# A change to a kernel

A Trainium2 kernel in raw Bass. Each change is traced through the code before it is run; then its result is given, and at the end why.

## The kernel

This version passes the check below. Parts that the changes do not touch are left out, as marked.

~~~python
from contextlib import ExitStack
import concourse.bass as bass
from concourse import mybir
P = 128
D = 256
DC = D // P
EPS = 1e-5
F32 = mybir.dt.float32
F32R = mybir.dt.float32r
BF16 = mybir.dt.bfloat16
U32 = mybir.dt.uint32
ALU = mybir.AluOpType
ACT = mybir.ActivationFunctionType
AX_X = mybir.AxisListType.X
class Scope:
    def __init__(self, nc, ctx, stage):
        self.nc, self.ctx, self.stage = nc, ctx, stage
# ... lines 18 to 23 left out
    def sb(self, name, shape, dt=F32):
        return self.ctx.enter_context(self.nc.sbuf_tensor(f"{self.stage}_{name}", shape, dt))
    def ps(self, name, shape, dt=F32):
        return self.ctx.enter_context(self.nc.psum_tensor(f"{self.stage}_{name}", shape, dt))
    def sem(self, name):
        self.sems.append(self.nc.alloc_semaphore(name=f"{self.stage}_{name}"))
        return self.sems[-1]
BLOCK = 512
BLOCKS = 23
CONSTANTS = ("ident", "cols", "iota")
# ... lines 34 to 82 left out
def stage_norm(nc, core, stage, x1, x2, weights):
    T, x = core["T"], core["x"]
    RING = 4
    G = T // RING
    with ExitStack() as ctx:
        s = Scope(nc, ctx, stage)
# ... lines 89 to 96 left out
        def _(sp):
            for n, (dst, src, _, _) in enumerate(weights):
                sp.dma_start(dst[:, :], src).then_inc(weights_in[n], 16)
# ... lines 100 to 106 left out
        def tiles(eng, step):
            for k in range(RING):
                step(0, k, "first")
# ... lines 110 to 136 left out
        def _(pe):
            def transposes(t, k):
                pe.wait_ge(xn_ready, t + 1)
                for c in range(DC):
                    mm = pe.transpose(tr[k][:, c, :], xn[:, k, c * P:(c + 1) * P], core["ident"][:, :])
# ... lines 142 to 150 left out
def stage_route(nc, core, stage, x1, x2, xn, route, router, weights, load=None):
    T, x = core["T"], core["x"]
    RING = 4
    G = T // RING
    E = router["E"]
    with ExitStack() as ctx:
        s = Scope(nc, ctx, stage)
# ... lines 158 to 175 left out
        before = s.sb("before", [P, P])
# ... lines 177 to 179 left out
        slot = s.sb("slot", [P, 2, T])
        many = s.sb("many", [P, E, E])
        fills, base = s.sb("fills", [P, E]), s.sb("base", [P, E])
        ends = [s.sb(f"ends{k}", [P, 2 * E]) for k in range(2)]
# ... lines 184 to 201 left out
        def _(sp):
# ... lines 203 to 207 left out
            for n, (dst, src, _, _) in enumerate(weights):
                sp.dma_start(dst[:, :], src).then_inc(weights_in[n], 16)
# ... lines 210 to 216 left out
        def _(pool):
            for k in range(2):
                pool.memset(run[k][:, 0:T, :], 0.0).then_inc(cleared, 1)
                pool.memset(ends[k][:, 0:E], 0.0).then_inc(cleared, 1)
# ... lines 221 to 229 left out
        def _(dve):
# ... lines 231 to 291 left out
            dve.tensor_reduce(ends[0][:, E:2 * E], many[:, :, :], AX_X, ALU.add).then_inc(sstep, 1)
            n += 2
            for k, shift in enumerate((1, 2, 4)):
                a, b = ends[k % 2], ends[(k + 1) % 2]
# ... lines 296 to 299 left out
            dve.tensor_scalar(base[:, :], ends[1][:, E - 1:2 * E - 1], float(BLOCK), None, ALU.mult).then_inc(sstep, 1)
            dve.tensor_tensor(passed[:, :, :], iota[:, 0:BLOCKS].unsqueeze(2).broadcast_to([P, BLOCKS, E]),
                              ends[1][:, E:2 * E].unsqueeze(1).broadcast_to([P, BLOCKS, E]), ALU.is_ge).then_inc(sstep, 1)
# ... lines 303 to 311 left out
            for k in range(2):
                dve.tensor_reduce(slot[:, k, :], pick[:, k, :, :], AX_X, ALU.add).then_inc(sstep, 1)
            dve.tensor_copy(route["expert"][:, :], expert[:, 1, :]).then_inc(sstep, 1)
            dve.wait_ge(sstep, n + 10)
            dve.tensor_copy(route["slot"][:, :, :], slot[:, :, :]).then_inc(sstep, 1)
# ... lines 317 to 334 left out
        def _(pe):
            def transposes(t):
                pe.wait_ge(xn_ready, t + 1)
                for c in range(DC):
                    mm = pe.transpose(tr[t % RING][:, c, :], xn[:, t, c * P:(c + 1) * P], core["ident"][:, :])
# ... lines 340 to 347 left out
            def turn(n):
                for j in range(RING):
                    mm = pe.matmul(lgp[:, n * RING + j, :], lgT[:, j * P:(j + 1) * P], core["ident"][0:E, 0:E], start=True, stop=True)
                mm.then_inc(turned, 1)
# ... lines 352 to 356 left out
            for t in range(T):
# ... lines 358 to 360 left out
                if t % RING == RING - 1:
                    logits(t // RING)
                    if t >= RING:
                        pe.wait_ge(lgT_done, t // RING)
                        turn(t // RING - 1)
            pe.wait_ge(lgT_done, G)
            turn(G - 1)
# ... lines 368 to 374 left out
def stage_experts(nc, core, stage, x1, x2, xn, route, first_up, first_dn, up_dram, dn_dram, NE, gather):
    T, x = core["T"], core["x"]
    F = up_dram.shape[2] // DC
    FT = F // P
    TT = BLOCK // P
    G = T // TT
    N = BLOCK
    slots_x, slots_y = route["slots_x"], route["slots_y"]
    with ExitStack() as ctx:
        s = Scope(nc, ctx, stage)
# ... lines 385 to 431 left out
        def _(pool):
            for t in range(T):
                for k in range(2):
                    at = bass.IndirectOffsetOnAxis(ap=route["slot"][:, k, t:t + 1], axis=0)
                    pool.indirect_dma_start(slots_x[:, :], at, xn[:, t, :], None).then_inc(scattered, 16)
# ... lines 437 to 451 left out
            for t in range(T if gather else 0):
                if t >= RING:
                    pool.wait_ge(added, t - RING + 1)
                for k in range(2):
                    at = bass.IndirectOffsetOnAxis(ap=route["slot"][:, k, t:t + 1], axis=0)
                    pool.indirect_dma_start(y_in[t % RING][:, k, :], None, slots_y[:, :], at).then_inc(y_got[t % RING], 16)
        @block.tensor
        def _(pe):
            def ups(n, parts, first):
                for f in range(FT):
                    if not first:
# ... lines 463 to 475 left out
            def downs(n, first):
                for f in range(FT - 1):
                    pe.wait_ge(h_split, n * FT + f + 1)
                    for u in range(2):
                        if f == 0 and not first:
# ... lines 481 to 489 left out
            def transposes(j, k):
# ... lines 491 to 493 left out
                for c in range(DC):
                    for t in range(TT):
                        mm = pe.transpose(tr[c][:, t * P:(t + 1) * P], xr[k][:, t, c * P:(c + 1) * P], core["ident"][:, :])
                mm.then_inc(tr_done, 1)
            for g in range(G):
                at = slice(g * N, (g + 1) * N)
                v1, v2 = ([v[:, c, at] for c in range(DC)] for v in (x1, x2))
# ... lines 501 to 514 left out
        def _(act):
            def silus(n, first):
                for f in range(FT):
                    act.wait_ge(hp_ready, n * FT + f + 1)
                    if not first:
# ... lines 520 to 572 left out
def stage_spikes(nc, core, stage, x1, x2, fc, pj, out_dram=None):
    T, x = core["T"], core["x"]
    STEPS, BETA, THRESHOLD = 5, 0.9, 1.0
    F = fc[0].shape[1] // DC
    FT = F // P
    HT = 4
    TT = 4
    G = T // TT
    N = TT * P
    L = 2 + 3 * (STEPS - 1)
    with ExitStack() as ctx:
        s = Scope(nc, ctx, stage)
# ... lines 585 to 604 left out
        def _(pe):
            with pe.Fori(0, G) as g:
                for half in range(FT // HT):
                    for f in range(HT):
# ... lines 609 to 611 left out
                        for w, v in ((fc1, x1), (fc1, x2), (fc2, x1)):
                            for c in range(DC):
                                at = c * F + (half * HT + f) * P
                                mm = pe.matmul(hp[f][:, :], w[:, at:at + P], v[:, c, bass.ts(g, N)],
# ... lines 616 to 618 left out
                    for f in range(HT):
# ... lines 620 to 622 left out
                        at = (half * HT + f) * D
                        for t in range(TT):
                            for k, (a, b) in enumerate(((h1, pj1), (h1, pj2), (h2, pj1))):
                                mm = pe.matmul(yp[:, t, 0:D], a[:, f, t * P:(t + 1) * P], b[:, at:at + D],
# ... lines 627 to 630 left out
        def _(act):
            act.sem_inc(act_done, HT)
            act.sem_inc(relu_done, 2)
            act.sem_inc(y_ready, 1)
# ... lines 635 to 666 left out
        def _(dve):
            dve.sem_inc(h_split, HT)
            dve.sem_inc(h_used, HT)
            dve.sem_inc(y_free, 1)
            def first(g):
# ... lines 672 to 687 left out
            chain = [first]
            for k in range(1, STEPS):
                chain += [decay(y if k == 1 else mem), reset(y if k == 1 else mem), count]
            chain.append(add_to_x)
            def neuron_steps(g, todo):
# ... lines 693 to 696 left out
                if L - 1 in todo:
                    dve.wait_ge(neuron, g * L + L)
                    dve.sem_inc(y_free, 1)
            with dve.Fori(0, G) as i:
                neuron_steps(i, range(L))
def wait_if(eng, sem, value):
    if not isinstance(value, int) or value > 0:
        eng.wait_ge(sem, value)
def stage_linear_attention(nc, core, stage, ins, slots_y, slot, share):
# ... lines 706 to 709 left out
    with ExitStack() as ctx:
        s = Scope(nc, ctx, stage)
        RING, PART, AHEAD = 8, 4, 6
# ... lines 713 to 731 left out
        o, sq, on, oT = s.sb("o", [P, 2, D]), s.sb("sq", [P, 2, D]), s.sb("on", [P, 2, D]), s.sb("oT", [P, DC, P])
# ... lines 733 to 744 left out
        names = ("xn_ready", "tr_done", "xT_done", "q_ready", "k_ready", "v_ready", "q_done", "k_done", "v_done",
                 "kt_ready", "kt_done", "a_ready", "masked", "o_ready", "o_done", "sq_done", "S_done", "ss_done",
# ... lines 747 to 758 left out
        def _(sp):
            for dst, src in ((w_nat[0], ins["lwq"]), (w_nat[1], ins["lwk"]), (wv, ins["lwv"]), (wo_raw, ins["lwo"])):
                sp.dma_start(dst[:, :, :], src.rearrange("p (c n) -> p c n", c=DC)).then_inc(w_in, 16)
            for dst, src in ((b_raw[0], ins["lbq"]), (b_raw[1], ins["lbk"]), (rms, ins["lrms"]), (keep, ins["keep_kq"])):
                sp.dma_start(dst[:, :], src).then_inc(w_in, 16)
# ... lines 764 to 770 left out
        def _(pool):
            pool.memset(half_neg[:, :], -0.5).then_inc(half_set, 1)
            pool.wait_ge(half_set, 1)
            def gather(t):
                if t >= RING:
                    pool.wait_ge(added, t - RING + 1)
                for k in range(2):
                    at = bass.IndirectOffsetOnAxis(ap=slot[:, k, t:t + 1], axis=0)
                    pool.indirect_dma_start(y_in[t % RING][:, k, :], None, slots_y[:, :], at).then_inc(y_got[t % RING], 16)
            def part_rstd(q):
                at = slice(q * PART, (q + 1) * PART)
                pool.wait_ge(var_done, q + 1)
                pool.tensor_tensor(ln["rstd"][:, at], var[:, at], half_neg[:, 0:PART], ALU.pow).then_inc(rstd_done, 1)
# ... lines 784 to 795 left out
        def _(pe):
            pe.wait_ge(w_in, 16 * 8)
            pe.wait_ge(fm_in, 16 * 2 * 4)
            for n, dst in enumerate((qp, kp)):
                for c in range(DC):
                    for j in range(DC):
                        mm = pe.matmul(dst[:, c * DC + j, :], w_nat[n][:, j, c * P:(c + 1) * P], blocks[n][:, :],
# ... lines 803 to 805 left out
            def x_transposes(t, k):
                pe.wait_ge(m["xn_ready"], t + 1)
                wait_if(pe, m["v_done"], t)
                for c in range(DC):
                    mm = pe.transpose(trp[:, c, :], xn[:, k, c * P:(c + 1) * P], core["ident"][:, :])
                mm.then_inc(m["tr_done"], 1)
            def qk(t, k):
                pe.wait_ge(m["xT_done"], t + 1)
                for n, (dst, read, ready) in enumerate(((qp, "q_done", "q_ready"), (kp, "k_done", "k_ready"))):
                    wait_if(pe, m[read], t)
                    wf = w_feat[n][:, :, :, :, :].rearrange("p c h s e -> p c (h s e)")
                    for f in range(NP):
                        for c in range(DC):
                            mm = pe.matmul(dst[:, f, :], wf[:, c, f * P:(f + 1) * P], xT[:, k, c, :],
# ... lines 820 to 825 left out
            def k_transposes(t, k):
                pe.wait_ge(m["k_done"], t + 1)
                pe.wait_ge(m["S_done"], t * 2 + 2)
                for f in range(NP):
                    mm = pe.transpose(ktp[:, f, :], kf[:, k, f, :], core["ident"][:, :])
                mm.then_inc(m["kt_ready"], 1)
            def inside(t, k):
# ... lines 833 to 835 left out
                for f in range(NP):
                    for odd in range(2):
                        r = slice(DF * odd, DF * odd + DF)
                        mm = pe.matmul(ap[odd][:, f, :], kf[r, k, f, :], qf[r, k, f, :], start=True, stop=True)
                        if f == NP - 1:
                            mm.then_inc(m["a_ready"], 1)
# ... lines 842 to 857 left out
            def o_transposes(t, k):
                pe.wait_ge(m["on_done"], t + 1)
                wait_if(pe, m["x_done"], t)
                for c in range(DC):
                    mm = pe.transpose(oTp[:, c, :], on[:, k, c * P:(c + 1) * P], core["ident"][:, :])
# ... lines 863 to 872 left out
            def step(t, k, has_next, _):
                if has_next:
                    x_transposes(t + 1, 1 - k)
                inside(t, k)
                if has_next:
                    qk(t + 1, 1 - k)
                first = isinstance(t, int) and t == 0
                if not first:
                    o_transposes(t - 1, 1 - k)
                if has_next:
                    values(t + 1, 1 - k)
                outputs(t, k)
                if not first:
                    project(t - 1)
                if has_next:
# ... lines 888 to 892 left out
        def _(act):
# ... lines 894 to 919 left out
            def step(t, k, has_next, _):
                if has_next:
                    front(t + 1, 1 - k)
                o_out(t, k)
                if has_next:
# ... lines 925 to 927 left out
        def _(dve):
# ... lines 929 to 931 left out
            dve.sem_inc(m["S_done"], 1)
# ... lines 933 to 944 left out
            def part_var(q):
                at = slice(q * PART, (q + 1) * PART)
                mean_sum, mean_diff, dev_sum, diff_sq = (tmp[:, n, at] for n in range(4))
                dve.wait_ge(raw_done, (q + 1) * PART)
                dve.tensor_tensor(mean_sum, raw[:, at, 1], raw[:, at, 4], ALU.add).then_inc(ln_step, 1)
                dve.tensor_tensor(mean_diff, raw[:, at, 1], raw[:, at, 4], ALU.subtract).then_inc(ln_step, 1)
                dve.tensor_tensor(dev_sum, raw[:, at, 2], raw[:, at, 5], ALU.add).then_inc(ln_step, 1)
                dve.wait_ge(ln_step, 6 * q + 3)
                dve.tensor_scalar(ln["mean"][:, at], mean_sum, 0.5, None, ALU.mult).then_inc(ln_step, 1)
# ... lines 954 to 957 left out
                dve.tensor_tensor(var[:, at], dev_sum, diff_sq, ALU.add).then_inc(var_done, 1)
# ... lines 959 to 975 left out
            def mask(t, k):
                wait_if(dve, m["o_ready"], t - 1)
                for half in range(2):
                    dve.wait_ge(m["a_ready"], t * 2 + half + 1)
# ... lines 980 to 1005 left out
            def step(t, k, has_next, has_two):
                first = isinstance(t, int) and t == 0
# ... lines 1008 to 1010 left out
                if not first:
                    oT_out(t - 1)
                if has_next:
                    v_out(t + 1, 1 - k)
                add_S(t)
                if not first:
# ... lines 1017 to 1025 left out
def stage_softmax_attention(nc, core, stage, ins):
# ... lines 1027 to 1029 left out
    qk_parts = nc.dram_tensor(f"{stage}_qk_parts", (2, 2, H * HD, Tok), F32, kind="Internal").ap()
    with ExitStack() as ctx:
        s = Scope(nc, ctx, stage)
        o_all = s.sb("o_all", [P, T, H, HD])
        with ExitStack() as mid:
            sv = Scope(nc, mid, f"{stage}v")
            v = sv.sb("v", [P, T, H, HD])
            softmax_project(nc, core, f"{stage}p", ins, qk_parts, v, H, HD)
            softmax_heads(nc, core, f"{stage}h", ins, qk_parts, v, o_all, H, HD)
        softmax_output(nc, core, f"{stage}o", ins, o_all, H, HD)
def softmax_project(nc, core, stage, ins, qk_parts, v, H, HD):
    T, x = core["T"], core["x"]
    TT = 4
    G = T // TT
    N = TT * P
    with ExitStack() as ctx:
        s = Scope(nc, ctx, stage)
# ... lines 1047 to 1059 left out
        def groups(eng, step):
            step(0, 0, "first")
# ... lines 1062 to 1066 left out
        def _(sp):
            sp.dma_start(w[:, :, :], ins["swqvk"].rearrange("p (c n) -> p c n", c=DC)).then_inc(w_in, 16)
            with sp.Fori(0, G) as g:
                for j in range(4):
                    sp.wait_ge(m["part2"], g * 4 + (j + 1))
                    dst = qk_parts[j // 2, :, (j % 2) * P:(j % 2 + 1) * P, bass.ts(g, N)]
                    sp.dma_start(dst.rearrange("a p n -> p a n"), parts[j][:, :, :].bitcast(F32)).then_inc(stored[j], 16)
# ... lines 1074 to 1076 left out
        def _(pe):
            pe.wait_ge(w_in, 16)
            def transposes(t, k):
                pe.wait_ge(m["xn_ready"], t + 1)
                wait_if(pe, m["xT_done"], t - 1)
                for c in range(DC):
                    mm = pe.transpose(trp[k][:, c, :], xn[:, k, c * P:(c + 1) * P], core["ident"][:, :])
# ... lines 1084 to 1119 left out
                    wait_if(act, stored[j], g * 16)
                    act.activation(parts[j][:, 0, :], qp[j][:, :], ACT.Copy).then_inc(m["part1"], 1)
                    if position != "last":
                        xT_out(g * TT + (TT + j), j % 2, 1 - k, j)
            groups(act, step)
        @block.vector
        def _(dve):
            dve_stats(dve, x, T, ln)
            def normalise(t, k):
                wait_if(dve, m["tr_done"], t - 1)
                dve_normalise(dve, xn[:, k, :], x, ln, t).then_inc(m["xn_ready"], 1)
            for t in range(TT):
                normalise(t, t % 2)
            def step(g, k, position):
                if position != "last":
                    normalise(g * TT + TT, 0)
                for j in range(4):
                    n = g * 4 + j
                    dve.wait_ge(m["part1"], n + 1)
                    dve.tensor_tensor(parts[j][:, 1, :], qp[j][:, :], parts[j][:, 0, :].bitcast(F32),
                                      ALU.subtract).then_inc(m["part2"], 1)
                    if position != "last" and j < TT - 1:
                        normalise(g * TT + (TT + j + 1), (j + 1) % 2)
                for j in range(TT):
                    t = g * TT + j
                    dve.wait_ge(m["v_ready"], t + 1)
                    dve.tensor_copy(v[:, t, :, :], vp[j % 2][:, :, :]).then_inc(m["v_done"], 1)
            groups(dve, step)
def heads_plan(G, TG, LAG, LEAD):
    steps = [(g, kt) for g in range(G) for kt in range(TG * (g + 1))]
    NS, N = len(steps), TG * P
    tiles = [(t, c) for t in range(TG * G) for c in range(t // TG + 1)]
    ends = {g: max(i for i, s in enumerate(steps) if s[0] == g) for g in range(G)}
    full = 65 + 2 * N / 0.96
    def columns(g, kt):
        return N - max(0, kt - TG * g) * P
    def width(t, c):
        return min(N, (t + 1) * P - c * N)
    def reduce_cost(t, c):
        return 65 + 2 * width(t, c) / 0.96 + (320 if t % TG == TG - 1 and c == t // TG else 0)
    order = [(0, *i) for i in tiles[LEAD:]] + [(1, *i) for i in tiles[:LEAD]]
    total = sum(reduce_cost(t, c) for _, t, c in order)
    work = [330 + 204 + 330 * columns(*s) / N for s in steps]
# ... lines 1163 to 1169 stand in the diff
            cols = columns(g, kt)
            pe = max(pe, exp_end[-2])
            while True:
                started = slot_end[-2] <= pe
                late = n < NS and done < due[i] - 2 * full or i == NS - 1 and n < NS
                if late:
                    pe = max(pe, slot_end[-2])
# ... lines 1177 to 1186 stand in the diff
                    rel, t, c = order[n]
                    at[i].append((rel, "max", t, c))
# ... lines 1189 to 1196 stand in the diff
                slot_end.append(dve + 60)
            pe += 100 + 230 * cols / N + (110 if kt >= TG * g else 0)
            for h in range(2):
                act = max(act, pe + 200) + 55 + 0.86 * cols
                exp_end.append(act + 60)
            j = (i - LAG) % NS
            if (period or i >= LAG) and j in ends.values():
                act += 400
                outs.append((act + 300, period - (i < LAG), steps[j][0]))
            pe = max(pe, exp_end[-2 * LAG - 1]) + 107 + 427 * min(1, columns(*steps[j]) / (N // 2))
    return steps, [i[1:] for items in at for i in items if i[0] == 1], at, ends
def softmax_heads(nc, core, stage, ins, qk_parts, v, o_all, H, HD):
    T = core["T"]
    Tok = T * P
    PAIRS = H // 2
    TG = 4
    G = T // TG
    N = TG * P
    M = HD + 1
    KA, KS = 3 * HD, 3 * HD + 2
# ... lines 1217 to 1223 stand in the diff
    load_at = {6 + 10 * piece: piece for piece in range(PIECES)}
    def spans(step):
        g, kt = steps[step]
        lo = max(0, kt - TG * g) * P
        return [(qh, max(lo - qh * HN, 0)) for qh in range(2) if lo < (qh + 1) * HN]
    evict = {i: g for g, i in enumerate(group_end)}
    def ends_group(item):
        return item[1] == "max" and item[2] % TG == TG - 1 and item[3] == item[2] // TG
    DONE = (-1, "out", G - 1, 0)
    def takes(item):
        return 1
    def here(items, has_prev, has_next):
        return [i for i in items if (has_next or i[0] <= 0) and (has_prev or i[0] >= 0)]
    def ring(has_prev, has_next):
        place, n = {}, 0
        for items in at:
            for item in here(items, has_prev, has_next):
                place[item] = n
                n += takes(item) + (PAD if item == DONE else 0)
        return place, n
    PAD = 0
    PAD = -ring(True, True)[1] % A_RING
    places = {(hp, hn): ring(hp, hn)[0] for hp in (False, True) for hn in (False, True)}
    NPRO = sum(takes((0, *i)) for i in first)
    NB0, NB = ring(False, True)[1], ring(True, True)[1]
    def ring_base(pair):
        return NPRO if isinstance(pair, int) and pair == 0 else NPRO + (NB0 - NB) + pair * NB
    def ring_slot(pair, off):
        return (NPRO + off) % A_RING if isinstance(pair, int) and pair == 0 else (NPRO + NB0 + off) % A_RING
    def first_places():
        n = 0
        for item in first:
            yield n, item
            n += takes((0, *item))
    with ExitStack() as ctx:
        s = Scope(nc, ctx, stage)
        qs = [s.sb(f"qs{k}", [P, Tok], F32R) for k in range(2)]
        ks = [s.sb(f"ks{k}", [P, Tok], F32R) for k in range(2)]
        vh = [s.sb(f"vh{k}", [P, T, 2, M]) for k in range(2)]
        p = [s.sb(f"p{k}", [P, 2, N]) for k in range(P_RING)]
# ... lines 1264 to 1270 stand in the diff
        zero = s.sb("zero", [P, 1])
        op_sb = [s.sb(f"op_sb{k}", [P, HN]) for k in range(2)]
        og = [s.sb(f"og{k}", [P, TG, 2, M]) for k in range(2)]
        rden = [s.sb(f"rden{k}", [P, TG, 2, 1]) for k in range(2)]
        st = [s.ps(f"st{k}", [P, N]) for k in range(ST_RING)]
# ... lines 1276 to 1282 stand in the diff
        m = {n: s.sem(n) for n in names}
        block = ctx.enter_context(nc.Block())
        LOAD = 16 * 10 * PIECES
        LAST = ring_base(PAIRS - 1) + ring(True, False)[1]
        def pairs(eng, body):
            body(0, 0, 0, False, True)
            body(1, 1, 0, True, True)
            with eng.Fori(0, PAIRS // 2 - 2) as i:
                body(i * 2 + 2, 0, i + 1, True, True)
                body(i * 2 + 3, 1, i + 1, True, True)
            body(PAIRS - 2, 0, PAIRS // 2 - 1, True, True)
            body(PAIRS - 1, 1, PAIRS // 2 - 1, True, False)
        def low(g, kt):
            return max(0, kt - TG * g) * P
        @block.sync
        def _(sp):
            for n, name in enumerate(("hide_kq2", "hide_qk2", "ident2")):
                sp.dma_start(mask_raw[:, n, :, :], ins[name]).then_inc(mask_in, 16)
            def load(pair, k, piece):
                cols = slice(piece * N, (piece + 1) * N)
                for h in range(2):
                    rows = bass.ds((pair * 2 + h) * HD, HD)
                    b = 64 * h
                    for n, part in enumerate((0, 0, 1)):
                        sp.dma_start(qs[k][b + n * HD:b + (n + 1) * HD, cols].bitcast(F32), qk_parts[0, part, rows, cols]).then_inc(qk_in[k], 16)
# ... lines 1308 to 1325 stand in the diff
                        sp.wait_ge(m["s_ready"], pair * (2 * NS) + 2 * i)
# ... lines 1327 to 1334 stand in the diff
        def _(pool):
            for k in range(2):
                for h in range(2):
                    b = 64 * h + 2 * HD
                    pool.memset(ks[k][b:b + 32, :].bitcast(F32), 1.0).then_inc(ones_set, 1)
                    pool.wait_ge(ones_set, 2 * k + h + 1)
                pool.memset(vh[k][:, :, :, HD:M], 1.0).then_inc(m["vh_ready"], 1)
                pool.wait_ge(m["vh_ready"], k + 1)
            pool.memset(zeros[:, :], 0.0).then_inc(const_done, 1)
            pool.memset(zero[:, :], 0.0).then_inc(zero_set, 1)
            pool.wait_ge(zero_set, 1)
            def take_v(pair, k):
                if not (isinstance(pair, int) and pair < 2):
                    pool.wait_ge(m["pv_done"], pair * NS - NS)
                pool.tensor_tensor(vh[k][:, :, :, 0:HD], v[:, :, bass.ds(pair * 2, 2), :],
                                   zero[:, :].unsqueeze(2).unsqueeze(3).broadcast_to([P, T, 2, HD]), ALU.add).then_inc(m["vh_ready"], 1)
            def maxima_parts(pair, g):
                n = pair * G + g
                k = g % 2
                pool.wait_ge(m["neg_done"], n + 1)
                wait_if(pool, m_in, n * 32 - 32)
                pool.tensor_tensor(neg_parts[k][:, :, 0, :], neg[k][:, :, :],
                                   zero[:, :].unsqueeze(2).broadcast_to([P, 2, TG]), ALU.add).then_inc(m["part1_done"], 1)
                pool.wait_ge(m["part1_done"], n + 1)
                pool.tensor_tensor(neg_parts[k][:, :, 1, :], neg[k][:, :, :], neg_parts[k][:, :, 0, :].bitcast(F32),
                                   ALU.subtract).then_inc(m["parts_done"], 1)
            def normalise(pair, g, place):
                n = pair * G + g
                k = g % 2
                pool.wait_ge(m["a_free"], place + 1 + A_RING)
                pool.wait_ge(m["rden_done"], n + 1)
                pool.tensor_tensor(o_all[:, g * TG:(g + 1) * TG, bass.ds(pair * 2, 2), :], og[k][:, :, :, 0:HD],
                                   rden[k][:, :, :, :].broadcast_to([P, TG, 2, HD]), ALU.mult).then_inc(m["norm_done"], 1)
            pool.sem_inc(m["parts_done"], 2)
            pool.sem_inc(m["norm_done"], 2)
            take_v(0, 0)
            for n, item in first_places():
                if ends_group((0, *item)):
                    maxima_parts(0, item[1] // TG)
            def body(pair, k, half, has_prev, has_next):
                for i, items in enumerate(at):
                    for item in here(items, has_prev, has_next):
                        rel, kind, a, b = item
                        if ends_group(item):
                            maxima_parts(pair + rel, b)
                        if kind == "out":
                            normalise(pair + rel, a, ring_base(pair) + places[has_prev, has_next][item])
                    if has_next and i == group_end[3]:
                        take_v(pair + 1, 1 - k)
            pairs(pool, body)
            normalise(PAIRS - 1, G - 1, LAST)
        @block.tensor
        def _(pe):
            def product_a(pair, k, t, c, slot, h):
                width = min(N, (t + 1) * P - c * N)
                b = 64 * h
                return pe.matmul(ap[slot][:, h, 0:width], qs[k][b:b + KA, t * P:(t + 1) * P],
                                 ks[k][b:b + KA, c * N:c * N + width], start=True, stop=c != t // TG)
            def mask_a(t, c, slot):
                width = (t + 1) * P - c * N
                for half in range(2):
                    for h in range(2):
                        b = 64 * h
                        mm = pe.matmul(ap[slot][:, h, width - P:width], ident[b:b + 64, half, :],
                                       hide_qk[b:b + 64, half, :], start=False, stop=(half == 1))
                return mm
            def pass_a(pair, k, t, c, place, slot):
                pe.wait_ge(m["a_free"], place + 1)
                for h in range(2):
                    mm = product_a(pair, k, t, c, slot, h)
# ... lines 1405 to 1415 stand in the diff
                for j in range(2):
                    mm = pe.transpose(ap[slot][:, 0, j * P:(j + 1) * P], op_sb[g % 2][:, j * P:(j + 1) * P], core["ident"][:, :])
                mm.then_inc(m["a_ready"], count)
            def item_of(pair, k, item, place, slot):
# ... lines 1420 to 1427 stand in the diff
                g, kt = steps[i]
                lo = low(g, kt)
                diagonal = kt >= TG * g
                bank = [st[(2 * i + h) % ST_RING] for h in range(2)]
                if beside:
                    (rel, _, t, c), place, slot = beside
                    ka = (1 - k) if rel else k
                if kt == 0:
                    pe.wait_ge(m_in, pair * (32 * G) + 32 * (g + 1))
                for h in range(2):
                    b = 64 * h
                    pe.wait_ge(m["exp_done"], pair * (2 * NS) + 2 * i + 1 + h)
                    mm = pe.matmul(bank[h][:, lo:N], ks[k][b:b + KS, kt * P:(kt + 1) * P],
                                   qs[k][b:b + KS, g * N + lo:(g + 1) * N], start=True, stop=not diagonal)
                    if not diagonal:
                        mm.then_inc(m["s_ready"], 1)
                    if beside:
                        if h == 0:
                            pe.wait_ge(m["a_free"], place + 1)
                        mm_a = product_a(pair + rel, ka, t, c, slot, 1 - h)
                if diagonal:
                    for half in range(2):
                        for h in range(2):
                            b = 64 * h
                            mm = pe.matmul(bank[h][:, lo:lo + P], ident[b:b + 64, half, :], hide_kq[b:b + 64, half, :],
                                           start=False, stop=(half == 1))
                            if half == 1:
                                mm.then_inc(m["s_ready"], 1)
                if beside:
                    if c == t // TG:
                        mm_a = mask_a(t, c, slot)
                    mm_a.then_inc(m["a_ready"], 1)
            def values(pair, k, i):
                g, kt = steps[i]
                n = pair * G + g
                if i == 0:
                    pe.wait_ge(m["vh_ready"], pair + 3)
                if kt == 0:
                    wait_if(pe, m["op_out"], n)
                pe.wait_ge(m["exp_done"], pair * (2 * NS) + 2 * i + 5)
                for qh, lo in spans(i):
                    for h in range(2):
                        strip = 32 * (2 * h + qh)
                        mm = pe.matmul(op[strip:strip + M, lo:HN], vh[k][:, kt, h, :],
# ... lines 1472 to 1477 left out
            for n, item in first_places():
                item_of(0, 0, (0, *item), n, n % A_RING)
            def body(pair, k, half, has_prev, has_next):
                entered = False
                for i in range(NS):
                    items = here(at[i], has_prev, has_next)
                    if not entered and any(item[0] > 0 for item in items):
                        entered = True
                        pe.wait_ge(qk_in[1 - k], (half + 1 + k) * LOAD)
                    placed = [(item, ring_base(pair) + places[has_prev, has_next][item],
                               ring_slot(pair, places[has_prev, has_next][item])) for item in items]
                    paired = placed[:1] if items and items[0][1] == "max" else []
                    scores(pair, k, i, paired[0] if paired else None)
                    for item, place, slot in placed[len(paired):]:
                        item_of(pair, k, item, place, slot)
                    j = i - LAG
                    if j >= 0:
                        values(pair, k, j)
                    elif has_prev:
                        values(pair - 1, 1 - k, NS + j)
            pairs(pe, body)
            for j in range(NS - LAG, NS):
                values(PAIRS - 1, 1, j)
            gather(PAIRS - 1, G - 1, LAST, LAST % A_RING, 1)
        @block.scalar
        def _(act):
            act.wait_ge(mask_in, 48)
            for n, dst in enumerate((hide_kq, hide_qk, ident)):
                act.activation(dst[:, :, :], mask_raw[:, n, :, :], ACT.Copy).then_inc(const_done, 1)
            act.sem_inc(m["exp_done"], 3)
            act.wait_ge(m["op_zeroed"], 1)
            def exps(pair, k, i):
                g, kt = steps[i]
                lo = low(g, kt)
                act.wait_ge(m["s_ready"], pair * (2 * NS) + 2 * i + 1)
                wait_if(act, m["pv_done"], pair * NS + i + 1 - P_RING)
                for h in range(2):
                    if h:
                        act.wait_ge(m["s_ready"], pair * (2 * NS) + 2 * i + 2)
                    act.activation(p[i % P_RING][:, h, lo:N], st[(2 * i + h) % ST_RING][:, lo:N], ACT.Exp,
                                   scale=SCALE).then_inc(m["exp_done"], 1)
            def op_copy(pair, i, base, out):
                g = evict[i]
                act.wait_ge(m["pv_done"], pair * NS + i + 1)
                if g >= 2:
                    wait_if(act, m["a_ready"], base + out[0, "out", g - 2, 0] + 1)
                elif not (isinstance(pair, int) and pair == 0):
                    act.wait_ge(m["a_ready"], prev_out(pair, g))
                act.activation(op_sb[g % 2][:, :], op[:, :], ACT.Copy).then_inc(m["op_out"], 1)
            def prev_out(pair, g):
                if g == 1:
                    return ring_base(pair) + places[True, True][DONE] + 1
                first_pair = isinstance(pair, int) and pair == 1
                return ring_base(pair - 1) + places[not first_pair, True][0, "out", G - 2, 0] + 1
            def body(pair, k, half, has_prev, has_next):
                for i in range(NS):
                    exps(pair, k, i)
                    j = i - LAG
                    if j in evict:
                        op_copy(pair, j, ring_base(pair), places[has_prev, has_next])
                    elif has_prev and NS + j in evict:
                        first_pair = isinstance(pair, int) and pair == 1
                        op_copy(pair - 1, NS + j, ring_base(pair - 1), places[not first_pair, True])
            pairs(act, body)
            for j in range(NS - LAG, NS):
                if j in evict:
                    op_copy(PAIRS - 1, j, ring_base(PAIRS - 1), places[True, False])
        @block.vector
        def _(dve):
            dve.sem_inc(m["a_free"], A_RING)
            def reduce(pair, t, c, place, slot):
                width = min(N, (t + 1) * P - c * N)
                g = t // TG
                dve.wait_ge(m["a_ready"], place + 1)
                dve.reduce_max(top[g % 2][:, :, t % TG, c:c + 1], ap[slot][:, :, 0:width], AX_X).then_inc(m["a_free"], 1)
                if t % TG == TG - 1 and c == g:
                    dve.wait_ge(m["a_free"], place + 1 + A_RING)
# ... lines 1555 to 1564 stand in the diff
                def by_tile(tile):
                    return tile[:, :, :, :].rearrange("p (q j) h e -> p j h q e", j=2)
                dve.wait_ge(m["a_ready"], place + 1)
                dve.wait_ge(m["norm_done"], n + 1)
                dve.reciprocal(by_tile(rden[g % 2]), src[:, :, :, :, HD:M]).then_inc(m["rden_done"], 1)
                dve.tensor_copy(by_tile(og[g % 2]), src[:, :, :, :, 0:M]).then_inc(m["a_free"], count)
            def item_of(pair, item, place, slot):
# ... lines 1572 to 1579 stand in the diff
                item_of(0, (0, *item), n, n % A_RING)
            def body(pair, k, half, has_prev, has_next):
                for items in at:
                    for item in here(items, has_prev, has_next):
                        off = places[has_prev, has_next][item]
                        item_of(pair, item, ring_base(pair) + off, ring_slot(pair, off))
            pairs(dve, body)
            take_out(PAIRS - 1, G - 1, LAST, LAST % A_RING, 1)
def softmax_output(nc, core, stage, ins, o_all, H, HD):
    T, x = core["T"], core["x"]
    with ExitStack() as ctx:
        s = Scope(nc, ctx, stage)
        wo = s.sb("wo", [P, DC, D])
        oT = s.sb("oT", [P, 4, DC, P])
        trp = [s.ps(f"trp{k}", [P, DC, P]) for k in range(4)]
        yp = [s.ps(f"yp{k}", [P, D]) for k in range(4)]
        w_in = s.sem("w_in")
        m = {n: s.sem(n) for n in ("tr_done", "oT_done", "y_ready", "x_done")}
        block = ctx.enter_context(nc.Block())
        @block.sync
        def _(sp):
            sp.dma_start(wo[:, :, :], ins["swo"].rearrange("p (c n) -> p c n", c=DC)).then_inc(w_in, 16)
        @block.tensor
        def _(pe):
            def transposes(t):
                wait_if(pe, m["oT_done"], t - 3)
                for c in range(DC):
                    o = o_all[:, t, c * (H // 2):(c + 1) * (H // 2), :].rearrange("p h e -> p (h e)")
                    mm = pe.transpose(trp[t % 4][:, c, :], o, core["ident"][:, :])
                mm.then_inc(m["tr_done"], 1)
            transposes(0)
            transposes(1)
            pe.wait_ge(w_in, 16)
            for t in range(T):
                if t + 2 < T:
                    transposes(t + 2)
                pe.wait_ge(m["oT_done"], t + 1)
                wait_if(pe, m["x_done"], t - 3)
                for c in range(DC):
                    mm = pe.matmul(yp[t % 4][:, :], oT[:, t % 4, c, :], wo[:, c, :], start=(c == 0), stop=(c == DC - 1))
                mm.then_inc(m["y_ready"], 1)
        @block.scalar
        def _(act):
            for t in range(T):
# ... lines 1624 to 1632 left out
def build(nc, ins, out_dram):
    Tok = ins["x"].shape[0]
    T = Tok // P
    with ExitStack() as ctx:
        s = Scope(nc, ctx, "core")
        NE = ins["up"].shape[0]
        core = dict(T=T, x=s.sb("x", [P, T, D]), ident=s.sb("ident", [P, P]), cols=s.sb("cols", [P, 4]),
                    iota=s.sb("iota", [P, 32]))
        slot, share = s.sb("slot", [P, 2, T], U32), s.sb("share", [P, 2, T])
        slots_x, slots_y = (nc.dram_tensor(n, (BLOCKS * BLOCK, D), F32, kind="Internal").ap() for n in ("slots_x", "slots_y"))
        for n, kind in enumerate(STAGES):
            if kind in ("moe", "spike"):
                with ExitStack() as parts:
                    sp = Scope(nc, parts, f"{kind}{n}")
                    x1 = sp.sb("xT1", [P, DC, Tok], F32R)
                    x2 = sp.sb("xT2", [P, DC, Tok], F32R)
                    first, second = (ins["up"][NE - 1], ins["dn"][NE - 1]) if kind == "moe" else (ins["fc"], ins["proj"])
                    weights = []
                    for j, src in enumerate((first, second)):
                        shape = list(src.shape)
                        weights.append((sp.sb(f"raw{j}", shape), src, sp.sb(f"first{j}", shape, F32R),
                                        sp.sb(f"second{j}", shape, F32R)))
                    if kind == "moe":
                        xn = sp.sb("xn", [P, T, D])
                        route = dict(slot=slot, share=share,
# ... lines 1658 to 1666 left out
            if kind == "lin":
                stage_linear_attention(nc, core, f"lin{n}", ins, slots_y, slot, share)
            if kind == "soft":
                stage_softmax_attention(nc, core, f"soft{n}", ins)
def kernel(**inputs):
# ... lines 1672 to 1692 left out
    arrays = {
# ... lines 1694 to 1698 left out
        "ident": np.eye(P, dtype=np.float32),
# ... lines 1700 to 1723 left out
    for name, v in arrays.items():
        ins[name] = nc.dram_tensor(f"in_{name}", v.shape, mybir.dt.from_np(v.dtype), kind="ExternalInput").ap()
    out = nc.dram_tensor("out_0", (x.shape[0] * x.shape[1], D), F32, kind="ExternalOutput").ap()
# ... lines 1727 to 1729 left out
~~~

## The check

Each version is built for the chip and then run in the instruction-level simulator with its race detector on. The run must end, and the outputs must be finite and agree with the reference within bounds. A version can fail by a data race, a semaphore race, a deadlock, NaN or inf, wrong values, a read of memory that it has not written, or a refusal by the build. The simulator fills memory that was never written with NaN and refuses most reads of bytes that still belong to an earlier tile. The race detector takes semaphore waits and drains, with what follows from them, as order. Queue order serves between TensorE's matmuls and transposes, except in the row-tile case below; on another engine it does not order a compute instruction's write after an earlier compute instruction's read, whatever the distance. It also counts as data races, when nothing orders them, two engines on one PSUM bank and 32-partition quadrant, reads included; two matmuls from different row tiles of one tiling mode into one bank and quadrant; and two Pool instructions in which different Q7 cores both read or both write the same 16 partitions, the cores being counted from each operand's start partition. A wait on an engine's compute instruction covers its earlier compute instructions. Most reads of SBUF or PSUM bytes last written under another tensor's name are refused, padding included.

## Change 1, to the kernel above

~~~diff
--- before.py
+++ after.py
@@ -1163,7 +1163,7 @@
     due = [sum(work[:i + 1]) / sum(work) * total for i in range(NS)]
     pe = act = dve = 0
     exp_end, slot_end, seen = [0] * 4, [0, 0], [0] * NS
-    turns, outs, values_end = [], [], {}
+    outs = []
     for period in range(4):
         at, done, n = [[] for _ in steps], 0, 0
         for i, (g, kt) in enumerate(steps):
@@ -1177,10 +1177,7 @@
                     started = True
                 if not started:
                     break
-                if turns and turns[0][0] <= pe and not late:
-                    at[i].append((turns[0][1] - period, "turn", turns.pop(0)[2], 0))
-                    pe, cost = pe + 150, 300
-                elif outs and outs[0][0] <= pe and not late:
+                if outs and outs[0][0] <= pe and not late:
                     at[i].append((outs[0][1] - period, "out", outs.pop(0)[2], 0))
                     pe, cost = pe + 350, 480
                 elif n < NS and done < due[i] + full:
@@ -1189,8 +1186,6 @@
                     cost = reduce_cost(t, c)
                     pe += 100 + 220 * width(t, c) / N + (110 if c == t // TG else 0)
                     n, done = n + 1, done + cost
-                    if cost > full:
-                        turns.append((max(dve, pe + 200) + cost + 1000, period + rel, t // TG))
                 else:
                     break
                 dve = max(dve, pe + 200) + cost
@@ -1217,7 +1212,7 @@
     SCALE = float(D) ** -0.5
     P_RING, ST_RING, A_RING, LAG = 4, 3, 2, 2
     HN = N // 2
-    steps, first, at, ends = heads_plan(G, TG, LAG, 10 * TG)
+    steps, first, at, ends = heads_plan(G, TG, LAG, 11 * TG)
     NS = len(steps)
     group_end = [ends[g] for g in range(G)]
     PIECES = G
@@ -1264,7 +1259,7 @@
         top = [s.sb(f"top{k}", [P, 2, TG, G]) for k in range(2)]
         neg = [s.sb(f"neg{k}", [P, 2, TG]) for k in range(2)]
         neg_parts = [s.sb(f"neg_parts{k}", [P, 2, 2, TG], F32R) for k in range(2)]
-        neg_rows = [s.sb(f"neg_rows{k}", [4 * TG, P], F32R) for k in range(2)]
+        neg_rows = nc.dram_tensor(f"{stage}_neg_rows", (2, 4 * TG, P), F32, kind="Internal").ap()
         mask_raw = s.sb("mask_raw", [P, 3, 2, P])
         hide_kq, hide_qk, ident = (s.sb(n, [P, 2, P], BF16) for n in ("hide_kq", "hide_qk", "identb"))
         zeros = s.sb("zeros", [P, N], BF16)
@@ -1276,7 +1271,7 @@
         ap = [s.ps(f"ap{k}", [P, 2, N]) for k in range(A_RING)]
         op = s.ps("op", [P, HN])
         mask_in, const_done, ones_set, m_in = (s.sem(n) for n in ("mask_in", "const_done", "ones_set", "m_in"))
-        zero_set = s.sem("zero_set")
+        zero_set, rows_in = s.sem("zero_set"), s.sem("rows_in")
         qk_in = [s.sem(f"qk_in{k}") for k in range(2)]
         names = ("a_ready", "a_free", "neg_done", "part1_done", "parts_done", "s_ready", "exp_done",
                  "pv_done", "op_out", "vh_ready", "rden_done", "norm_done", "op_zeroed")
@@ -1308,18 +1303,24 @@
                     src = qk_parts[1, 0:2, rows, cols]
                     sp.dma_start(ks[k][b:b + 2 * HD, cols].bitcast(F32), src).then_inc(qk_in[k], 16)
                     sp.dma_start(ks[k][b + 2 * HD:b + 3 * HD, cols].bitcast(F32), qk_parts[1, 0, rows, cols]).then_inc(qk_in[k], 16)
-            def maxima(pair, k, g, place):
-                sp.wait_ge(m["a_free"], place + 1 + A_RING)
+            def maxima(pair, k, g):
+                n = pair * G + g
+                wait_if(sp, m_in, n * 32 - 32)
+                sp.wait_ge(m["parts_done"], n + 3)
+                sp.dma_start(neg_rows[g % 2].rearrange("r p -> p r"),
+                             neg_parts[g % 2][:, :, :, :].rearrange("p h a t -> p (h a t)").bitcast(F32),
+                             allow_slow_non_contiguous=True).then_inc(rows_in, 16)
+                sp.wait_ge(rows_in, pair * (16 * G) + 16 * (g + 1))
                 for h in range(2):
                     dst = qs[k][64 * h + KA:64 * h + KS, g * N:(g + 1) * N]
-                    sp.dma_start(dst.bitcast(F32).rearrange("a (t p) -> a t p", p=P),
-                                 neg_rows[g % 2][2 * TG * h:2 * TG * (h + 1), :].bitcast(F32)).then_inc(m_in, 16)
+                    sp.dma_start(dst.bitcast(F32), neg_rows[g % 2, 2 * TG * h:2 * TG * (h + 1), :]
+                                 .rearrange("(a t) p -> a (t p)", a=2)).then_inc(m_in, 16)
             sp.wait_ge(ones_set, 4)
             for piece in range(PIECES):
                 load(0, 0, piece)
             for n, item in first_places():
-                if item[0] == "turn":
-                    maxima(0, 0, item[1], n)
+                if ends_group((0, *item)):
+                    maxima(0, 0, item[1] // TG)
             def body(pair, k, half, has_prev, has_next):
                 for i, items in enumerate(at):
                     if has_next and i in load_at:
@@ -1327,8 +1328,8 @@
                         load(pair + 1, 1 - k, load_at[i])
                     for item in here(items, has_prev, has_next):
                         rel, kind, a, b = item
-                        if kind == "turn":
-                            maxima(pair + rel, (1 - k) if rel else k, a, ring_base(pair) + places[has_prev, has_next][item])
+                        if ends_group(item):
+                            maxima(pair + rel, (1 - k) if rel else k, b)
             pairs(sp, body)
             sp.wait_ge(m_in, 32 * G * PAIRS)
         @block.gpsimd
@@ -1405,11 +1406,6 @@
                 if c == t // TG:
                     mm = mask_a(t, c, slot)
                 mm.then_inc(m["a_ready"], 1)
-            def turn(pair, g, place, slot):
-                pe.wait_ge(m["a_free"], place + 1)
-                pe.wait_ge(m["parts_done"], pair * G + g + 3)
-                pe.transpose(ap[slot][0:4 * TG, 0, 0:P], neg_parts[g % 2][:, :, :, :].rearrange("p h a t -> p (h a t)").bitcast(F32),
-                             core["ident"][:, :]).then_inc(m["a_ready"], 1)
             def gather(pair, g, place, slot, count):
                 pe.wait_ge(m["a_free"], place + 1)
                 pe.wait_ge(m["op_out"], pair * G + g + 1)
@@ -1420,8 +1416,6 @@
                 rel, kind, a, b = item
                 if kind == "max":
                     pass_a(pair + rel, (1 - k) if rel else k, a, b, place, slot)
-                elif kind == "turn":
-                    turn(pair + rel, a, place, slot)
                 else:
                     gather(pair + rel, a, place, slot, 1 + (PAD if item == DONE else 0))
             def scores(pair, k, i, beside):
@@ -1555,10 +1549,6 @@
                     dve.wait_ge(m["parts_done"], pair * G + g + 1)
                     dve.tensor_reduce(neg[g % 2][:, :, :], top[g % 2][:, :, :, 0:g + 1], AX_X, ALU.max,
                                       negate=True).then_inc(m["neg_done"], 1)
-            def rows_out(pair, g, place, slot):
-                dve.wait_ge(m["a_ready"], place + 1)
-                wait_if(dve, m_in, pair * (32 * G) + 32 * g)
-                dve.tensor_copy(neg_rows[g % 2][:, :], ap[slot][0:4 * TG, 0, 0:P]).then_inc(m["a_free"], 1)
             def take_out(pair, g, place, slot, count):
                 n = pair * G + g
                 src = ap[slot][:, 0, 0:2 * P].rearrange("p (j h q e) -> p j h q e", j=2, h=2, q=2)
@@ -1572,8 +1562,6 @@
                 rel, kind, a, b = item
                 if kind == "max":
                     reduce(pair + rel, a, b, place, slot)
-                elif kind == "turn":
-                    rows_out(pair + rel, a, place, slot)
                 else:
                     take_out(pair + rel, a, place, slot, 1 + (PAD if item == DONE else 0))
             for n, item in first_places():
~~~

### Trace

1. The diff, hunk by hunk.
- `heads_plan`: `turns` is gone, so items are only "max" and "out".
- LEAD goes from `10 * TG` to `11 * TG`, which changes `first` and the ring places.
- `neg_rows` goes from two SBUF F32R tiles to a DRAM tensor (2, 16, 128).
- New semaphore `rows_in`.
- SP `maxima`: waits on `m_in` and `parts_done`, stores `neg_parts` transposed into DRAM, waits `rows_in`, then starts two loads into `qs` rows KA:KS, each `m_in` +16.
- SP prologue and body now trigger on `ends_group`.
- PE `turn` is removed, with its waits on `a_free` and `parts_done`.
- DVE `rows_out` is removed, with its waits on `a_ready` and `wait_if(dve, m_in, pair * (32 * G) + 32 * g)`.

2. Sizes. BLOCKS is 23 and the shifts 1, 2, 4 suggest E = 8, so 2*Tok/512 + 7 = 23 gives Tok = 4096, T = 32, G = 8, NS = 4*36 = 144. The line that sets the input shape is left out. `tiles` has the same 144 entries: 4, 8, 12, 16 for groups 0 to 3 (40 in all), then t = 16 with c = 0..4. LEAD 44 makes `first` end at t = 16, c = 3. It holds the end items of groups 0, 1, 2 and 3. Old LEAD 40 held those four too.

3. Are the indices right? In the prologue an item is ("max", t, c), so `item[1] // TG` is g. In the body, `rel, kind, a, b` gives b = c = t // TG for an end item, so `maxima(pair + rel, ..., b)` gets g. Pool uses the same test and the same argument, so both walk n in the same order.

4. Layout. `neg_parts` is [P, h, a, t], flattened to 16 columns, r = 8h + 4a + t. The store fills `neg_rows[g % 2]` viewed "p r", shape 128 by 16 on both sides. The load takes rows 8h to 8h+8 as "(a t) p -> a (t p)" with a = 2, giving [2, 512], matching the two rows KA:KS and N = 512 columns. The values land as before. The store moves 2048 single elements, 128 per engine over 16 engines, far below 65,535 descriptors. The bitcasts leave F32 on both sides, so there is no cast on SP. DRAM is a legal target and the name carries the stage.

5. Is `neg_rows` written before it is read? SP waits `rows_in` at 16(n+1) after each store and starts no second store before that wait, so each value has one source. The store waits `parts_done` n+3. Pool seeds that with 2 and adds one per group, so n+3 means group n's parts are in place. Both facts close there.

6. Does anything write-after-read fail on `neg_parts`? Pool group n overwrites `neg_parts[g % 2]` from n-2. It waits `m_in` at 32(n-1). Any `m_in` increment from group n-2 or later is issued by SP after its `rows_in` wait for n-2, so the store's read is over. That holds even if the count is mixed.

7. Can `m_in` be mixed? Run the prologue.
- n = 0: the wait value is -32, skipped. `parts_done` >= 3, store, `rows_in` >= 16, loads 0A and 0B start, +16 each.
- n = 1: the value is 0, skipped. `parts_done` >= 4. Pool's group 1 has `wait_if(pool, m_in, n * 32 - 32)` = 0, also skipped. Pool needs `neg_done` 2, and DVE needs `parts_done` for group 1, pair*G+g+1 = 2, met by the seed. None of these needs `m_in`. Store 1, `rows_in` >= 32, loads 1A and 1B start.
- n = 2: SP and Pool wait `m_in` >= 32.

8. Does the `rows_in` wait at 32 imply 0A and 0B have landed? It covers only stores 0 and 1. 0A has an outermost dimension of 2, so its data runs on few engines, while the store spreads over more. The Trainium skill's DMA page states that completion is not FIFO per issuing engine and that only the full count of a semaphore shows a DMA has landed, with the warning that two DMAs in flight on one semaphore can satisfy a wait early. So the rows_in wait gives no order for 0A and 0B.

9. With 0A, 0B, 1A and 1B all in flight, `m_in` can reach 32 from 0A + 1A, or 1A + 1B, with 0B outstanding. The wait at 32 for n = 2 can thus be met by different increments. What SP does next is store 2 into `neg_rows[0]`, which 0B reads.

10. Does another engine hold group 1 back? PE in the prologue runs `item_of` for `first_places`; the first `scores`, with `pe.wait_ge(m_in, pair * (32 * G) + 32 * (g + 1))`, comes after all 44 items, and its own value of 32 is one that the mixture can meet. The removed DVE line waited `m_in` at 32n before group n's rows existed, so in the old version every earlier load had finished before group n's started. Nothing printed replaces it: the new SP wait is one group short.

11. A middle trip. For pair 1, group 4, n = 12, SP waits 32*11 = 352. Group 11's loads start without a wait on `m_in` for group 10's, since group 11 waited only 320. PE's earlier score waits may order some cases by distance, but the prologue is straight-line and has none.

12. Remaining places. Rewriting `qs[1-k]` rows for the next pair: `parts_done` follows `neg_done`, the reduce, `a_ready`, and PE products issued after the previous pair's scores on that buffer, so it is ordered. Deadlock: SP's new waits are on Pool and its own DMAs, and Pool's waits on `m_in` ask for groups two back, which SP has already issued in the same order. No cycle appears. Ring bookkeeping: `takes` is 1 for both kinds and PAD is recomputed. SBUF shrinks.

13. Weighing. Layout, indices, operands and progress hold. The fault is the `m_in` threshold at 32(n-1) while two groups' loads share the semaphore, first at n = 2 in the prologue. It is structural on every schedule. The forecast is a semaphore race on `m_in`.

Verdict before the run: it fails with a semaphore race (chance of passing: 10 in 100).

### Result

The version failed with a semaphore race.

~~~text
SemaphoreRace: SP (I-15481) waits for semaphore $103 soft4h_m_in >= 32, which can be met by SP (I-15473) (incremented it to 16), SP (I-15474) (incremented it to 32) and also by SP (I-15478) (incremented it to 48), SP (I-15479) (incremented it to 64): on hardware the wait may pass after either.
~~~

## Trying a fix

Steps 7 to 10 found this: at n = 2 the wait for 32 is I-15481, I-15473 and I-15474 are 0A and 0B, and I-15478 and I-15479 are 1A and 1B. SP must wait for 32n, as the removed DVE line did, before it issues group n's store and loads.

~~~diff
--- before.py
+++ after.py
@@ -1306,5 +1306,5 @@
             def maxima(pair, k, g):
                 n = pair * G + g
-                wait_if(sp, m_in, n * 32 - 32)
+                wait_if(sp, m_in, n * 32)
                 sp.wait_ge(m["parts_done"], n + 3)
                 sp.dma_start(neg_rows[g % 2].rearrange("r p -> p r"),
~~~

Group n's loads now follow a wait for all 32n earlier increments, so the waits of Pool, PE and SP on m_in each have one meaning, and neg_rows and neg_parts are reused only after their reads. Every awaited load is already issued, so SP adds no cycle. The remaining risk is a fault hidden behind the first one, in the new item order, the ring places or the transposed store. It weighs little against a structural cure. Chance of passing: 84 in 100.

The patched version passed the check.

The run confirms that the semaphore race is gone and that no other fault showed behind it; the patched version was not run on a chip. The patch cures the fault at its threshold and keeps the DRAM route of the change. It gives up one overlap: group n's store can no longer run beside group n-1's loads. The "must" above is too strict for the store: a wait for 32n placed after the `rows_in` wait, just before the loads, would order the increments as well. Group n-1's loads would then follow a wait for 32(n-1), which covers the reads of the half of `neg_rows` that store n overwrites. That placement was not run. No other printed wait needs the same mend.

## Why change 1 failed

The deciding rule, that different increments must not meet one wait, comes from the message; the Trainium skill's DMA page warns likewise of DMAs that share a semaphore. Before the change, `wait_if(dve, m_in, pair * (32 * G) + 32 * g)` kept one group's loads in flight.

Chip harm is unclear. By that page, a [2, 512] load uses k = 2, the lowest-numbered engines, and the 128-row store k = 16. The store's strongly ordered increments on those two engines land after the earlier loads' writes. That suggests that `rows_in` ordered them, against the message's "on hardware the wait may pass after either". If so, the patch adds an order that the checker needs and that a chip already had.

The trace in hindsight. The forecast was right. Steps 7 and 9 decided it: no wait at n = 0 and 1, then `m_in >= 32` with four loads issued.

Step 8 does not follow from the page it cites, as a claim about the chip: "the rows_in wait gives no order for 0A and 0B". By the DMA page the store's 16 engines include the two that carry those loads, and its increments there land after every earlier write from them. Step 9's "with 0B outstanding" inherits this; the checker did not credit that order for the increments of `m_in`.

Step 2's Tok and E rested on left-out lines, but the fault does not need them. The overwrite of `neg_rows[0]` that step 9 names is absent from the patched version, where group 2 waits for 64 before its store. The result does not settle it for the failing one.

To carry over. For each wait for at least a count, check that every increment it does not count is ordered after the wait, or after the increments it counts. Here it is enough that all earlier groups' increments are in before the next group's loads start, and computing the waits for the first three groups shows whether they are. An intervening wait on another DMA's semaphore did not count as that order for the checker.
